# A change to a kernel

A Trainium2 kernel in raw Bass. Each change is traced through the code before it is run; then its result is given, and at the end why.

## The inputs

From the reference program:

~~~python
kernel_name = 'mk_gnn_preln_d2_gnn_r8_378f46'
~~~

The reference program's inputs, by name, type and shape:

~~~text
x: float32 [6250, 128]
src: int32 [200000]
dst: int32 [200000]
edge_attr_128: float32 [200000, 128]
L0_gnn_msg_W1: float32 [384, 128]
L0_gnn_msg_b1: float32 [128]
L0_gnn_msg_W2: float32 [128, 128]
L0_gnn_msg_b2: float32 [128]
L0_gnn_upd_W1: float32 [256, 128]
L0_gnn_upd_b1: float32 [128]
L0_gnn_upd_W2: float32 [128, 128]
L0_gnn_upd_b2: float32 [128]
L0_gnn_ln_gamma: float32 [128]
L0_gnn_ln_beta: float32 [128]
L1_gnn_W_l: float32 [128, 128]
L1_gnn_b_l: float32 [128]
L1_gnn_W_r: float32 [128, 128]
L1_gnn_b_r: float32 [128]
L1_gnn_att: float32 [4, 32]
L1_gnn_bias: float32 [128]
~~~

## The kernel

This version passes the check below. Parts that the changes do not touch are left out, as marked.

~~~python
from contextlib import ExitStack
import concourse.bass as bass
from concourse import mybir
F32 = mybir.dt.float32
BF16 = mybir.dt.bfloat16
I32 = mybir.dt.int32
I16 = mybir.dt.int16
ALU = mybir.AluOpType
ACT = mybir.ActivationFunctionType
P = 128
J = 4
EG = P * J
W = 32
H = 4
U = 8
NTB = 7
HALF = NTB * P // 2
BIG = 1.0e30
# ... lines 19 to 23 left out
SLOPE = 0.2
# ... lines 25 to 29 left out
def hold(eng, sem, count):
    if isinstance(count, int) and count <= 0:
        return
    eng.wait_ge(sem, count)
    if not isinstance(count, int):
        eng.sem_inc(GATES[str(eng.engine)], 1)
# ... lines 36 to 41 left out
        rnd = rnd - 1
# ... lines 43 to 47 left out
    for rnd in range(min(peel, full)):
# ... lines 49 to 55 left out
        last = full if rest else full - 1
# ... lines 57 to 68 left out
def gnn_program(nc, t):
    N = t["x"].shape[0]
    E = t["src"].shape[0]
# ... lines 72 to 76 left out
    NR = -(-E // (EG * U))
    G = NR * U
    NBLK = -(-G // P)
    while G % NBLK:
        NBLK += 1
    GB = G // NBLK
    LAST = N - (N // P) * P
# ... lines 84 to 86 left out
    k.NR, k.G, k.NBLK, k.GB, k.LAST = NR, G, NBLK, GB, LAST
    k.groups = -(-E // EG)
    k.tiles = -(-N // P)
# ... lines 90 to 93 left out
    with ExitStack() as ctx:
# ... lines 95 to 103 left out
        k.tab_l = dram("tab_l", [NP, P], F32)
        k.tab_r = dram("tab_r", [NP, P], F32)
        k.tab_r3 = dram("tab_r3", [NP, 3, P], BF16)
        k.tab_es = dram("tab_es", [H, NP], F32)
        k.dst_rows = dram("dst_rows", [G, EG], I16)
        k.X = sb("X", [P, NT, P], F32)
        k.HT = sb("HT", [P, NP + LEAD * P], F32)
        k.acc = sb("acc", [P, 2, NP], F32)
# ... lines 112 to 120 left out
        k.ident = sb("ident", [P, P], F32)
        k.ones = sb("ones", [P, P], F32)
# ... lines 123 to 135 left out
        k.eps = sb("eps", [P, 1], F32)
# ... lines 137 to 139 left out
        k.u1 = sb("u1", [P, 2, P], F32)
        k.u2 = sb("u2", [P, P], F32)
        k.wl = sb("wl", [P, P], F32)
        k.wr = sb("wr", [P, P], F32)
        k.wlr = sb("wlr", [P, 2, P], F32)
        k.w2u = sb("w2u", [P, P], F32)
        k.b2u = sb("b2u", [P, 1], F32)
        k.wsum = sb("wsum", [P, P], F32)
        k.ub2_bc = sb("ub2_bc", [P, P], F32)
# ... lines 149 to 151 left out
        k.gamma_bc = sb("gamma_bc", [P, P], F32)
        k.beta_bc = sb("beta_bc", [P, P], F32)
        k.blr_bc = sb("blr_bc", [P, 2, P], F32)
        k.ub1 = sb("ub1", [P, 1], F32)
        k.bl = sb("bl", [P, 1], F32)
        k.br = sb("br", [P, 1], F32)
        k.blr = sb("blr", [P, 1], F32)
        k.bias = sb("bias", [P, 1], F32)
# ... lines 160 to 162 left out
        k.att_wn = sb("att_wn", [P, P], F32)
        k.bank = [ctx.enter_context(nc.psum_tensor(f"bank{i}", [P, 512], F32)) for i in range(8)]
# ... lines 165 to 192 left out
def prelude(nc, t, k, ctx, sems, ring, xn, at, r1, spare, stats):
    E, G, GB, NBLK, NT = k.E, k.G, k.GB, k.NBLK, k.NT
# ... lines 195 to 226 left out
    def tiles(c):
        return slice(c * CH, c * CH + size(c))
    def wide(c):
        return slice(0, size(c) * P)
    def loaded(c):
        return next(n for n in range(len(cuts) - 1) if cuts[n + 1] > c * CH)
    n_x = [16 * ((min(b, nt) > a) + (bool(k.LAST) and a <= nt < b)) for a, b in zip(cuts, cuts[1:])]
    n_rows = 16 * (sum(1 for b in range(NBLK) if full > b * GB) + bool(rest))
# ... lines 235 to 338 left out
    def first_scalar(act):
# ... lines 340 to 342 left out
        for n in range(NC + 3):
# ... lines 344 to 351 left out
            if 0 <= n - 1 < NC:
# ... lines 353 to 355 left out
                for q in range(min(size(c), CH - 1)):
                    i = c * CH + q
                    last = act.activation(xn[c % 2][:, q, :], k.X[:, i, :], ACT.Identity, scale=rs[:, i:i + 1],
                                          bias=nm[:, i:i + 1])
# ... lines 360 to 375 left out
    def first_gpsimd(pool):
# ... lines 377 to 399 left out
        def scale(c):
# ... lines 401 to 491 left out
    def first_vector(dve, idx_ready):
        links = [0]
        def link(ins):
            links[0] += 1
            ins.then_inc(s["s_chain"], 1)
            dve.wait_ge(s["s_chain"], links[0])
# ... lines 498 to 506 left out
        for n in range(steps):
# ... lines 508 to 539 left out
            if 0 <= n - 1 < NC:
# ... lines 541 to 543 left out
                dve.scalar_tensor_tensor(out=nm[:, tiles(c)], in0=mv[:, tiles(c), 0], scalar=-1.0, in1=rs[:, tiles(c)],
                                         op0=ALU.mult, op1=ALU.mult).then_inc(s["a_nm"], 1)
# ... lines 546 to 596 left out
        for c in range(2):
            dve.wait_ge(s["a_bp"], c + 1)
            dve.tensor_tensor(bt[c][:, 0:early(c), :],
                              p_ab[c][:, 0:early(c) * P].rearrange("p (t d) -> p t d", d=P),
                              k.b1_bc[:].unsqueeze(1).to_broadcast([P, early(c), P]), ALU.add).then_inc(s["a_b"], 1)
        for c in range(2):
            dve.wait_ge(s["a_hi"], c + 1)
            dve.tensor_tensor(r1[c][:, 0:early(c), :], bt[c][:, 0:early(c), :], b3[c][:, 0:early(c), 0, :],
                              ALU.subtract).then_inc(s["a_r"], 1)
        for c in range(2):
            dve.wait_ge(s["a_mid"], c + 1)
            dve.tensor_tensor(b3[c][:, 0:early(c), 2, :], r1[c][:, 0:early(c), :], b3[c][:, 0:early(c), 1, :],
                              ALU.subtract).then_inc(s["a_lo"], 1)
# ... lines 610 to 633 left out
def stage_indices(dve, k, r, g, half):
    dve.tensor_copy(r.idx[half][:], k.src_t[:, bass.ds(g, U // 2), :]).then_inc(r.s_idx, 1)
def gather_rounds(pool, k, r, table, s_freed):
    def body(rnd, slots, _):
        for u in slots:
            g = rnd * U + u
            half, i = u // (U // 2), u % (U // 2)
# ... lines 641 to 652 left out
        self.groups = -(-k.E // EG)
# ... lines 654 to 661 left out
class Chain:
    def __init__(self, eng, sem, size, step):
        self.eng, self.sem, self.size, self.step, self.n = eng, sem, size, step, 0
    def link(self, ins):
        self.n += 1
        assert self.n <= self.size
        ins.then_inc(self.sem, 1)
        hold(self.eng, self.sem, self.step * self.size + self.n)
    def done(self):
# ... lines 671 to 683 left out
def general_hot(dve, k, hot, g, w):
    return dve.scalar_tensor_tensor(
        out=hot[:], in0=k.iota_w[:].unsqueeze(1).to_broadcast([P, J, W]), scalar=k.gen_base[:, bass.ds(w, 1)],
        in1=k.dst_t[:, bass.ds(g, 1), :].rearrange("p a j -> p (a j)").unsqueeze(2).to_broadcast([P, J, W]),
        op0=ALU.add, op1=ALU.is_equal)
def edges_mlp(nc, t, k):
    G, NR = k.G, k.NR
    ea = t["edge_attr_128"]
    full, rest = k.E // EG, k.E % EG
    with ExitStack() as ctx:
        sems = Sems(nc, ctx)
        r = edge_slots(ctx, nc, sems, "m", 2 * U)
# ... lines 696 to 702 stand in the diff
        attr_t = [sb(f"m_attr_t{q}", [P, EG], F32) for q in range(2)]
        hot_t = [sb(f"m_hot_t{q}", [P, EG], BF16) for q in range(2)]
        hot = [sb(f"m_hot{q}", [P, J, W], F32) for q in range(4)]
        pre = [sb(f"m_pre{q}", [P, EG], F32) for q in range(2)]
        hid = [sb(f"m_hid{q}", [P, J, P + 1], F32) for q in range(2)]
        part = [sb(f"m_part{q}", [P, P + 1], F32) for q in range(2)]
        p_attr, p_hid, p_sums = k.bank[0:2], k.bank[2:4], k.bank[4:6]
        p_part = [b[:, 0:P + 1] for b in p_sums]
        p_agg = [b[:, 2 * P:2 * P + 2 * W] for b in p_sums]
        p_t, p_y = k.bank[6], k.bank[7]
        tiles = sb("n_tiles", [P, 10, P], F32)
        hot_wide = hot[0][:].unsqueeze(1).rearrange("p a j w -> p a (j w)")
        tile_v, tile_u, tile_y, tile_t1, tile_hx, tile_zb, tile_zt, tile_r1 = (tiles[:, n] for n in range(8))
        tile_h, tile_hb, tile_ht, tile_b, tile_br, tile_t2 = tile_v, tile_v, tile_u, tile_y, tile_t1, tile_hx
        tile_rows = tiles[:, 8:10]
        tile_b3 = sb("n_b3", [P, 3, P], BF16)
        first_sync, store_early, first_scalar, first_gpsimd, first_tensor, first_vector = prelude(
            nc, t, k, ctx, sems, r.ring, [b[:].rearrange("p (t d) -> p t d", d=P) for b in attr_t],
            [b[:].rearrange("p (t d) -> p t d", d=P) for b in pre],
            [hid[1][:, :, 0:P], hot_wide],
            tiles[:].rearrange("p n d -> p (n d)"),
            hid[0][:].rearrange("p j d -> p (j d)")[:, 0:6 * k.NT])
        tile_r3 = sb("n_r3", [P, 3, P], BF16)
# ... lines 726 to 733 stand in the diff
            return bass.ds(b * P, P)
        def x_tile(b):
            return k.X[:, bass.ds(b, 1), :].rearrange("p a d -> p (a d)")
        def summed(b):
            return min((b + 1) * U + LATE, k.groups) if isinstance(b, int) else (b + 1) * U + LATE
        def lead(rnd):
            return None if isinstance(rnd, int) and rnd >= k.groups // U else rnd
        def pe_tile(pe, rnd, u):
            b, c, d = tile(rnd, 2), tile(rnd, 3), lead(rnd)
            if u == 4 and d is not None:
                hold(pe, s["n_hb"], d + 1)
                hold(pe, s["n_bb"], d)
                if b is not None:
                    hold(pe, s["n_ys"], b + 1)
                pe.matmul(p_y[:, 0:P], lhsT=tile_hb, rhs=k.w1[:, 1, :], start=True, stop=True).then_inc(s["n_bp"], 1)
            if u == 7 and d is not None:
                hold(pe, s["n_bb"], d + 1)
            if u == 0 and b is not None:
                hold(pe, s["m_agg"], summed(b))
                hold(pe, s["n_zb"], b)
                pe.matmul(p_t[:, 0:P], lhsT=k.u1[:, 0, :], rhs=k.HT[:, cols(b)], start=True, stop=False)
                pe.matmul(p_t[:, 0:P], lhsT=k.w2u[:], rhs=k.acc[:, 0, cols(b)], start=False, stop=True
                          ).then_inc(s["n_u"], 1)
            if u == 2 and b is not None:
                hold(pe, s["n_hx"], b + 1)
                hold(pe, s["n_ut"], b + 1)
                pe.matmul(p_y[:, 0:P], lhsT=tile_u, rhs=k.u2[:], start=True, stop=False)
                pe.matmul(p_y[:, 0:P], lhsT=tile_hx, rhs=k.ident[:], is_transpose=True, start=False,
# ... lines 762 to 768 stand in the diff
                hold(pe, s["n_mc"], b)
                pe.transpose(p_t[:, 0:P], tile_h, k.ident[:]).then_inc(s["n_hp"], 1)
            if u == 7 and b is not None:
                hold(pe, s["n_ht"], b + 1)
                pe.matmul(p_t[:, 0:P], lhsT=k.wlr[:, 0, :], rhs=tile_ht, start=True, stop=True)
                pe.matmul(p_t[:, P:2 * P], lhsT=k.wsum[:], rhs=tile_ht, start=True, stop=True)
                pe.matmul(p_y[:, 0:2 * P], lhsT=tile_ht, rhs=k.wlr[:].rearrange("p a d -> p (a d)"), start=True,
                          stop=True).then_inc(s["n_d"], 1)
        def act_tile(act, rnd, u):
            b, c, d = tile(rnd, 2), tile(rnd, 3), lead(rnd)
            if u == 3 and d is not None:
                if b is not None:
                    act.wait_ge(s["n_ut"], b + 1)
                after(act, s["n_bp"], d)
                act.activation(tile_hb, k.HT[:, bass.ds((d + LEAD) * P, P)], ACT.Copy).then_inc(s["n_hb"], 1)
            if u == 6 and d is not None:
                act.wait_ge(s["n_bb"], d + 1)
                after(act, s["n_bst"], 16 * d)
                act.activation(tile_b3[:, 0, :], tile_b, ACT.Copy).then_inc(s["n_bhi"], 1)
            if u == 7 and d is not None:
                act.wait_ge(s["n_br"], d + 1)
                act.activation(tile_b3[:, 1, :], tile_br, ACT.Copy).then_inc(s["n_bmid"], 1)
            if u == 1 and b is not None:
                act.activation(tile_hx, k.HT[:, cols(b)], ACT.Copy).then_inc(s["n_hx"], 1)
            if u == 1 and c is not None:
                act.wait_ge(s["n_d"], c + 1)
                act.activation(k.acc[:, 0, cols(c)], p_t[:, 0:P], ACT.Identity, bias=k.bl[:, 0:1])
                act.activation(tile_zb, p_t[:, P:2 * P], ACT.Identity, bias=k.blr[:, 0:1]).then_inc(s["n_zb"], 1)
                act.wait_ge(s["n_rows"], c + 1)
                after(act, s["n_rout"], 16 * c)
                act.activation(tile_r3[:, 0, :], tile_rows[:, 1, :], ACT.Copy).then_inc(s["n_hi"], 1)
            if u == 3 and c is not None:
                act.wait_ge(s["n_r1"], c + 1)
                act.activation(tile_r3[:, 1, :], tile_r1, ACT.Copy).then_inc(s["n_mid"], 1)
            if u == 4 and b is not None:
                act.wait_ge(s["n_var"], b + 1)
                act.activation(sd[:], mv[:, 1:2], ACT.Sqrt, bias=k.eps[:, 0:1]).then_inc(s["n_sd"], 1)
            if u == 5 and b is not None:
                act.wait_ge(s["n_var2"], b + 1)
                act.activation(sd2[:], mv2[:, 1:2], ACT.Sqrt, bias=k.eps[:, 0:1]).then_inc(s["n_sd2"], 1)
            if u == 5 and c is not None:
                act.wait_ge(s["n_m"], c + 1)
                act.activation(k.HT[:, cols(c)], p_t[:, 0:P], ACT.Copy).then_inc(s["n_mc"], 1)
            if u == 6 and b is not None:
                act.wait_ge(s["n_nm2"], b + 1)
                act.activation(tile_h, x_tile(b), ACT.Relu, scale=rs2[:, 0:1], bias=nm2[:, 0:1]
                               ).then_inc(s["n_h2"], 1)
            if u == 7 and b is not None:
                act.wait_ge(s["n_hp"], b + 1)
                act.activation(tile_ht, p_t[:, 0:P], ACT.Copy).then_inc(s["n_ht"], 1)
        def dve_tile(dve, rnd, u):
            b, c, d = tile(rnd, 2), tile(rnd, 3), lead(rnd)
            if u == 6 and d is not None:
                hold(dve, s["n_bhi"], d + 1)
                dve.tensor_tensor(tile_br, tile_b, tile_b3[:, 0, :], ALU.subtract).then_inc(s["n_br"], 1)
            if u == 7 and d is not None:
                hold(dve, s["n_bmid"], d + 1)
                dve.tensor_tensor(tile_b3[:, 2, :], tile_br, tile_b3[:, 1, :], ALU.subtract).then_inc(s["n_blo"], 1)
            if u == 2 and d is not None:
                dve.tensor_scalar(k.acc[:, :, bass.ds((d + 1) * P, P)], k.ones[:].unsqueeze(1).to_broadcast([P, 2, P]),
                                  0.0, None, ALU.mult).then_inc(s["n_clr"], 1)
            if u == 0 and c is not None:
                hold(dve, s["n_d"], c + 1)
                hold(dve, s["n_lout"], 16 * c)
                dve.tensor_tensor(tile_rows[:], p_y[:, 0:2 * P].rearrange("p (a d) -> p a d", a=2), k.blr_bc[:], ALU.add
                                  ).then_inc(s["n_rows"], 1)
            if u == 1 and b is not None:
                hold(dve, s["n_u"], b + 1)
                dve.scalar_tensor_tensor(out=tile_v, in0=k.acc[:, 1, cols(b)], scalar=k.b2u[:, 0:1], in1=p_t[:, 0:P],
                                         op0=ALU.mult, op1=ALU.add).then_inc(s["n_v"], 1)
                hold(dve, s["n_v"], b + 1)
                dve.tensor_scalar(tile_u, tile_v, k.ub1[:, 0:1], 0.0, ALU.add, ALU.max).then_inc(s["n_ut"], 1)
                dve.tensor_copy(k.acc[:, 1, cols(b)], k.ones[:])
            if u == 1 and c is not None:
                hold(dve, s["n_zb"], c + 1)
                dve.scalar_tensor_tensor(out=tile_zt, in0=tile_zb, scalar=SLOPE, in1=tile_zb, op0=ALU.mult,
                                         op1=ALU.max).then_inc(s["n_zt"], 1)
            if u == 2 and c is not None:
                hold(dve, s["n_hi"], c + 1)
                dve.tensor_tensor(tile_r1, tile_rows[:, 1, :], tile_r3[:, 0, :], ALU.subtract).then_inc(s["n_r1"], 1)
            if u == 3 and b is not None:
                hold(dve, s["n_y"], b + 1)
                dve.tensor_tensor(tile_y, p_y[:, 0:P], k.ub2_bc[:], ALU.add).then_inc(s["n_ys"], 1)
                hold(dve, s["n_ys"], b + 1)
                dve.bn_stats(st[:], tile_y).then_inc(s["n_st"], 1)
                hold(dve, s["n_st"], b + 1)
                dve.bn_aggr(mv[:], st[:]).then_inc(s["n_var"], 1)
                hold(dve, s["n_var"], b + 1)
                dve.scalar_tensor_tensor(out=tile_t1, in0=tile_y, scalar=mv[:, 0:1], in1=k.gamma_bc[:],
                                         op0=ALU.subtract, op1=ALU.mult).then_inc(s["n_t1"], 1)
            if u == 4 and b is not None:
                hold(dve, s["n_sd"], b + 1)
                dve.reciprocal(rs[:], sd[:]).then_inc(s["n_rs"], 1)
                hold(dve, s["n_rs"], b + 1)
                dve.scalar_tensor_tensor(out=tile_t2, in0=tile_t1, scalar=rs[:, 0:1], in1=k.beta_bc[:],
                                         op0=ALU.mult, op1=ALU.add).then_inc(s["n_t2"], 1)
                hold(dve, s["n_t2"], b + 1)
                dve.tensor_tensor(x_tile(b), x_tile(b), tile_t2, ALU.add).then_inc(s["n_x"], 1)
                hold(dve, s["n_x"], b + 1)
                dve.bn_stats(st2[:], x_tile(b)).then_inc(s["n_st2"], 1)
                hold(dve, s["n_st2"], b + 1)
                dve.bn_aggr(mv2[:], st2[:]).then_inc(s["n_var2"], 1)
            if u == 4 and c is not None:
                hold(dve, s["n_mid"], c + 1)
                dve.tensor_tensor(tile_r3[:, 2, :], tile_r1, tile_r3[:, 1, :], ALU.subtract).then_inc(s["n_lo"], 1)
            if u == 5 and b is not None:
                hold(dve, s["n_sd2"], b + 1)
                dve.reciprocal(rs2[:], sd2[:]).then_inc(s["n_rs2"], 1)
                hold(dve, s["n_rs2"], b + 1)
                dve.scalar_tensor_tensor(out=nm2[:], in0=mv2[:, 0:1], scalar=-1.0, in1=rs2[:], op0=ALU.mult,
                                         op1=ALU.mult).then_inc(s["n_nm2"], 1)
            if u == 5 and d is not None:
                hold(dve, s["n_bp"], d + 1)
                dve.tensor_tensor(tile_b, p_y[:, 0:P], k.b1_bc[:], ALU.add).then_inc(s["n_bb"], 1)
        def sp_left(sp, b):
            hold(sp, s["n_rows"], b + 1)
            sp.dma_start(k.tab_l[cols(b), :], tile_rows[:, 0, :]).then_inc(s["n_lout"], 16)
        def sp_right(sp, b):
            hold(sp, s["n_lo"], b + 1)
            sp.dma_start(k.tab_r3[cols(b), :, :], tile_r3[:]).then_inc(s["n_rout"], 16)
        def sp_ahead(sp, d):
# ... lines 890 to 896 stand in the diff
                sp.dma_start(attr[u][0:rest // J, :, :],
                             ea[g * EG:k.E, :].rearrange("(p j) d -> p j d", j=J)).then_inc(r.s_in[u], 16)
            else:
                sp.dma_start(attr[u][:], ea[bass.ds(g * EG, EG), :].rearrange("(p j) d -> p j d", j=J)
                             ).then_inc(r.s_in[u], 16)
            sp.dma_start(r.row[u][:], k.dst_rows[bass.ds(g, 1), :].to_broadcast([P, EG])).then_inc(r.s_in[u], 16)
        def load_targets(sp, g, u):
            n0 = sp.value_load(k.base_i[0:1, bass.ds(g, 1)], min_val=0, max_val=k.NP - W)
            sp.dma_start(r.win[u][:], k.tab_b3[bass.ds(n0, W), :, :].rearrange("w c d -> (w c) d")
                         ).then_inc(r.s_in[u], 16)
        n_in = 16 * 3
        gen = General(sems, k, "x", "in idx got attrp attr hp chain sum h hot aggp acc")
# ... lines 909 to 911 left out
        pre_b, pre_a, hid_g, hot_g = pre[0], pre[1], hid[0], hot[0]
# ... lines 913 to 949 left out
        def general_scalar(act):
            def group(g):
                hold(act, x["attrp"], g + 1)
                act.activation(attr_t[0][:], p_attr[0][:], ACT.Copy).then_inc(x["attr"], 1)
                hold(act, x["sum"], g + 1)
                act.activation(hid_g[:, :, 0:P], pre_b[:].rearrange("p (j d) -> p j d", d=P), ACT.Relu).then_inc(x["h"], 1)
            gen.each_group(act, group)
        def general_vector(dve):
            def group(g):
# ... lines 959 to 965 left out
                def window(w, step):
                    general_hot(dve, k, hot_g, g, w).then_inc(x["hot"], 1)
                    hold(dve, x["aggp"], step + 1)
                    cols = k.acc[:, :, bass.ds(w * W, W)]
                    dve.tensor_tensor(cols, cols, p_sums[0][:, 0:2 * W].rearrange("p (c w) -> p c w", c=2), ALU.add
                                      ).then_inc(x["acc"], 1)
# ... lines 972 to 974 left out
        with nc.Block() as block:
            @block.sync
            def _(sp):
                first_sync(sp)
                sp.wait_ge(k.s_flag, 1)
                with sp.If(is_fast(sp, k)):
                    def body(rnd, slots, _):
# ... lines 982 to 988 left out
                        for u in slots:
                            g = rnd * U + u
                            hold(sp, s["m_hp"], g + 1 - U)
                            load_edges(sp, g, u)
                            if u == 0:
                                if not (isinstance(rnd, int) and rnd < 2):
                                    sp_ahead(sp, rnd - 2)
                                    hold(sp, s["n_bst"], 16 * (rnd - 2))
                            load_targets(sp, g, u)
                            if not (isinstance(rnd, int) and rnd < 4):
                                if u == 2:
                                    sp_left(sp, rnd - 4)
# ... lines 1001 to 1012 stand in the diff
            @block.gpsimd
            def _(pool):
                first_gpsimd(pool)
                with pool.If(is_fast(pool, k)):
                    gather_rounds(pool, k, r, k.tab_a, s["m_sum"])
                with pool.Else():
                    general_gpsimd(pool)
            @block.tensor
            def _(pe):
                first_tensor(pe)
                with pe.If(is_fast(pe, k)):
                    def body(rnd, slots, tail):
                        for u in slots:
# ... lines 1026 to 1032 left out
                            if at := before(rnd, u, 1, tail):
# ... lines 1034 to 1043 left out
                                last.then_inc(s["m_hp"], 1)
                            if at := before(rnd, u, 2, tail):
                                g, q = at[0] * U + at[1], at[1]
                                hold(pe, s["m_h"], g + 1)
                                hold(pe, s["m_agg"], g - 1)
                                for j in range(J):
                                    last = pe.matmul(p_sums[q % 2][j * W:(j + 1) * W, 0:P + 1], lhsT=hot[q % 4][:, j, :],
                                                     rhs=hid[q % 2][:, j, :], start=True, stop=True,
                                                     tile_position=(0, j * W))
                                last.then_inc(s["m_partp"], 1)
                            if at := before(rnd, u, 3, tail):
                                g, q = at[0] * U + at[1], at[1]
                                hold(pe, s["m_part"], g + 1)
                                pe.matmul(p_agg[q % 2][:, 0:W], lhsT=part[q % 2][:, 0:P], rhs=k.diag_w[:],
                                          start=True, stop=True)
                                pe.matmul(p_agg[q % 2][:, W:2 * W], lhsT=part[q % 2][:, P:P + 1].to_broadcast([P, P]),
                                          rhs=k.diag_w[:], start=True, stop=True).then_inc(s["m_aggp"], 1)
                            if not tail:
                                pe_tile(pe, rnd, u)
# ... lines 1063 to 1068 stand in the diff
            @block.scalar
            def _(act):
                first_scalar(act)
                with act.If(is_fast(act, k)):
                    act.wait_ge(s["m_ones"], 1)
                    def body(rnd, slots, tail):
                        for u in slots:
                            if not tail:
# ... lines 1077 to 1079 left out
                                after(act, s["m_hp"], g - 1)
                                act.activation(attr_t[u % 2][:], p_attr[u % 2][:], ACT.Copy).then_inc(s["m_attr"], 1)
                            if at := before(rnd, u, 1, tail):
                                g, q = at[0] * U + at[1], at[1]
                                after(act, s["m_sum"], g + 1)
                                after(act, s["m_partp"], g - 1)
                                act.activation(hid[q % 2][:, :, 0:P], pre[q % 2][:].rearrange("p (j d) -> p j d", d=P),
                                               ACT.Relu).then_inc(s["m_h"], 1)
                            if at := before(rnd, u, 2, tail):
                                g, q = at[0] * U + at[1], at[1]
                                after(act, s["m_partp"], g + 1)
                                after(act, s["m_aggp"], g - 1)
                                act.activation(part[q % 2][:], p_part[q % 2], ACT.Copy
                                               ).then_inc(s["m_part"], 1)
# ... lines 1094 to 1099 stand in the diff
            def _(dve):
                def idx_ready(dve):
                    for half in range(2):
                        stage_indices(dve, k, r, half * (U // 2), half)
                first_vector(dve, idx_ready)
                for q in range(2):
                    last = dve.memset(hid[q][:, :, P:P + 1], 1.0)
                last.then_inc(s["m_ones"], 1)
                with dve.If(is_fast(dve, k)):
                    def body(rnd, slots, tail):
                        for u in slots:
                            if not tail:
                                g = rnd * U + u
                                hold(dve, r.s_in[u], n_in * (rnd + 1))
                                hold(dve, s["m_hp"], g - 1)
# ... lines 1115 to 1117 left out
                                dve.scalar_tensor_tensor(
# ... lines 1119 to 1121 left out
                                    .to_broadcast([P, J, W]), op0=ALU.add, op1=ALU.is_equal).then_inc(s["m_masks"], 1)
                            if at := before(rnd, u, 1, tail):
# ... lines 1124 to 1127 left out
                                dve.tensor_tensor(pre[q % 2][:], p_hid[q % 2][:],
                                                  r.got[q][:].rearrange("p j d -> p (j d)"), ALU.add).then_inc(s["m_sum"], 1)
                                if q % (U // 2) == U // 2 - 1:
                                    stage_indices(dve, k, r, g + 1 + U // 2, q // (U // 2))
                            if at := before(rnd, u, 3, tail):
# ... lines 1133 to 1135 left out
                                if u == 3 and not tail and lead(rnd) is not None:
                                    hold(dve, s["n_clr"], rnd + 1)
                                hold(dve, s["m_agg"], g)
                                dve.tensor_tensor(k.acc[:, :, bass.ds(n0, W)], k.acc[:, :, bass.ds(n0, W)],
                                                  p_agg[q % 2].rearrange("p (c w) -> p c w", c=2),
                                                  ALU.add).then_inc(s["m_agg"], 1)
                            if not tail:
                                dve_tile(dve, rnd, u)
# ... lines 1144 to 1149 stand in the diff
        sems.clear()
def nodes_middle(nc, t, k, sems):
    N2 = NTB * P
    halves = [slice(0, HALF), slice(HALF, N2)]
    with ExitStack() as ctx:
        s = sems.named("b_aggp b_agg b_up b_u b_updp b_y b_yt b_st b_var b_sd b_rs b_nm b_yn b_g b_bt b_x b_st2 "
                       "b_var2 b_sd2 b_rs2 b_nm2 b_h2 b_h2p b_h2t b_xp b_xr b_xl b_kept b_zb b_z b_esp b_es b_rp "
                       "b_lp b_lrow b_rrow b_hi b_r b_mid b_lo b_out")
        def sb(name, shape, dt=F32):
# ... lines 1159 to 1185 left out
        def both(buf, first):
# ... lines 1187 to 1189 left out
        with nc.Block() as block:
# ... lines 1191 to 1248 left out
            def _(act):
                with act.If(is_slow(act, k)):
                    def body(_, at_):
# ... lines 1252 to 1257 left out
                        if j is not None:
                            hold(act, s["b_var"], j + 1)
                            act.activation(sd[:], mv[:, :, 1], ACT.Sqrt, bias=k.eps[:, 0:1]).then_inc(s["b_sd"], 1)
# ... lines 1261 to 1265 left out
                        if j is not None:
                            hold(act, s["b_nm"], j + 1)
                            for q in range(NTB):
                                last = act.activation(yn[:, q, :], tile_of(2, q), ACT.Identity, scale=rs[:, q:q + 1],
                                                      bias=nm[:, q:q + 1])
                            last.then_inc(s["b_yn"], 1)
                        if l is not None:
                            hold(act, s["b_xp"], l + 1)
                            hold(act, s["b_kept"], l)
                            for b, cols in enumerate(halves):
                                last = act.activation(xrt[:, cols], k.bank[6 + b][:, 0:HALF], ACT.Identity,
                                                      bias=k.br[:, 0:1])
                            last.then_inc(s["b_xr"], 1)
                            for b, cols in enumerate(halves):
                                last = act.activation(xlt[:, cols], k.bank[4 + b][:, 0:HALF], ACT.Identity,
                                                      bias=k.bl[:, 0:1])
                            last.then_inc(s["b_xl"], 1)
                        if j is not None:
                            hold(act, s["b_var2"], j + 1)
                            act.activation(sd2[:], mv2[:, :, 1], ACT.Sqrt, bias=k.eps[:, 0:1]).then_inc(s["b_sd2"], 1)
# ... lines 1286 to 1291 left out
                        if j is not None:
                            hold(act, s["b_nm2"], j + 1)
                            hold(act, s["b_h2p"], j)
                            for q in range(NTB):
                                last = act.activation(h2[:, q, :], k.X[:, bass.ds(j * NTB + q, 1), :], ACT.Relu,
                                                      scale=rs2[:, q:q + 1], bias=nm2[:, q:q + 1])
# ... lines 1298 to 1401 left out
def edges_attention(nc, t, k, sems):
    G, NR = k.G, k.NR
    with ExitStack() as ctx:
# ... lines 1405 to 1438 left out
        def act_den(act, b, done=0):
# ... lines 1440 to 1514 left out
        def general_tensor(pe):
            def group(g):
                hold(pe, y["got"], 16 * 2 * J * (g + 1))
                for j in range(J):
                    for v in range(2):
                        last = pe.matmul(p_z[0][:, j * P:(j + 1) * P], lhsT=got[v][:, j, :], rhs=k.ident[:],
                                         is_transpose=True, start=(v == 0), stop=(v == 1))
# ... lines 1522 to 1626 left out
        with nc.Block() as block:
# ... lines 1628 to 1653 left out
            def _(pe):
                with pe.If(is_fast(pe, k)):
                    def body(rnd, slots, tail):
                        for u in slots:
# ... lines 1658 to 1665 left out
                            if at := before(rnd, u, 1, tail):
# ... lines 1667 to 1671 left out
                                for j in range(J):
# ... lines 1673 to 1675 left out
                                    last = pe.matmul(p_z[q % 2][:, e], lhsT=r.got[q][:, j, :], rhs=k.ident[:],
                                                     is_transpose=True, start=False, stop=True)
# ... lines 1678 to 1707 left out
            def _(act):
                act.wait_ge(s["t_tiny"], 1)
                with act.If(is_fast(act, k)):
                    def body(rnd, slots, tail):
                        for u in slots:
# ... lines 1713 to 1724 left out
                            if at := before(rnd, u, 3, tail):
# ... lines 1726 to 1728 left out
                                act.activation(a_row[q % 2][:], logit[q % 2][:], ACT.Exp, scale=-1.0,
                                               bias=den_max[q % 4][:, 1:2], accum_out=den_max[q % 4][:, 0:1]
# ... lines 1731 to 1736 left out
                            if at := before(rnd, u, 1, tail):
# ... lines 1738 to 1740 left out
                                act.activation(pen[q % 4][:], hot_t[q % 2][:], ACT.Identity, bias=big[:, 0:1],
                                               scale=-BIG).then_inc(s["t_pen"], 1)
# ... lines 1743 to 1755 left out
            def _(dve):
                dve.memset(tiny[:], TINY).then_inc(s["t_tiny"], 1)
                with dve.If(is_fast(dve, k)):
# ... lines 1759 to 1761 left out
                    def body(rnd, slots, tail):
                        for u in slots:
# ... lines 1764 to 1781 left out
                            if at := before(rnd, u, 3, tail):
# ... lines 1783 to 1786 left out
                                dve.tensor_tensor_reduce(out=logit[q % 2][:], in0=p_e[q % 2][:], in1=pen[q % 4][:],
                                                         scale=1.0, scalar=3.0e38, op0=ALU.add, op1=ALU.min,
# ... lines 1789 to 1858 left out
~~~

## The check

Each version is built for the chip and then run in the instruction-level simulator with its race detector on. The run must end, and the outputs must be finite and agree with the reference within bounds. A version can fail by a data race, a semaphore race, a deadlock, NaN or inf, wrong values, a read of memory that it has not written, or a refusal by the build. The simulator fills memory that was never written with NaN and refuses most reads of bytes that still belong to an earlier tile. The race detector takes semaphore waits and drains, with what follows from them, as order. Queue order serves between TensorE's matmuls and transposes, except in the row-tile case below; on another engine it does not order a compute instruction's write after an earlier compute instruction's read, whatever the distance. It also counts as data races, when nothing orders them, two engines on one PSUM bank and 32-partition quadrant, reads included; two matmuls from different row tiles of one tiling mode into one bank and quadrant; and two Pool instructions in which different Q7 cores both read or both write the same 16 partitions, the cores being counted from each operand's start partition. A wait on an engine's compute instruction covers its earlier compute instructions. Most reads of SBUF or PSUM bytes last written under another tensor's name are refused, padding included.

## Change 1, to the kernel above

~~~diff
--- before.py
+++ after.py
@@ -696,7 +696,7 @@
         s = sems.named("m_masks m_ones m_attrp m_attr m_hp m_sum m_h m_partp m_part m_aggp m_agg "
                        "n_hx n_u n_v n_ut n_y n_ys n_st n_var n_t1 n_sd n_rs n_t2 n_x n_st2 n_var2 n_sd2 n_rs2 n_nm2 n_h2 "
                        "n_hp n_ht n_d n_zb n_rows n_hi n_zt n_m n_mc n_r1 n_mid n_lo n_lout n_rout n_hb n_bp n_bb n_bhi "
-                       "n_br n_bmid n_blo n_bst n_clr")
+                       "n_br n_bmid n_blo n_bst n_clr n_dt n_al")
         def sb(name, shape, dt):
             return ctx.enter_context(nc.sbuf_tensor(name, shape, dt))
         attr = [r.ring[:, U + u] for u in range(U)]
@@ -726,8 +726,137 @@
         st, st2 = sb("n_st", [P, 6], F32), sb("n_st2", [P, 6], F32)
         mv, mv2 = sb("n_mv", [P, 2], F32), sb("n_mv2", [P, 2], F32)
         sd, sd2, rs, rs2, nm2 = (sb("n_" + n, [P, 1], F32) for n in ("sd", "sd2", "rs", "rs2", "nm2"))
+        alone = k.tiles - 2
+        both = slice(alone * P, k.tiles * P)
+        pair_v, pair_u = (pre[0][:, n * 2 * P:(n + 1) * 2 * P] for n in range(2))
+        pair_hx, pair_ht = (pre[1][:, n * 2 * P:(n + 1) * 2 * P] for n in range(2))
+        pair_y, pair_t1 = (hid[0][:, 2 * n:2 * n + 2, 0:P] for n in range(2))
+        pair_t2, pair_h = (hid[1][:, 2 * n:2 * n + 2, 0:P] for n in range(2))
+        pair_rows = attr_t[0][:].rearrange("p (t a d) -> p t a d", t=2, a=2)
+        pair_zb, pair_zt = (attr_t[1][:, n * 2 * P:(n + 1) * 2 * P] for n in range(2))
+        pair_r1 = tiles[:, 6:8]
+        pair_r3 = attr[0].bitcast(BF16).rearrange("p j d -> p (j d)")[:, 0:6 * P].rearrange("p (t c d) -> p t c d", t=2, c=3)
+        small = hot[0][:].rearrange("p j w -> p (j w)")
+        pair_st, pair_st2 = (small[:, n * 12:(n + 1) * 12].rearrange("p (t n) -> p t n", t=2) for n in range(2))
+        pair_mv, pair_mv2 = (small[:, 24 + n * 4:28 + n * 4].rearrange("p (t n) -> p t n", t=2) for n in range(2))
+        pair_sd, pair_sd2, pair_rs, pair_rs2, pair_nm2 = (small[:, 32 + n * 2:34 + n * 2] for n in range(5))
+        pair_x = k.X[:, alone:k.tiles, :]
+        def half(q):
+            return slice(q * P, (q + 1) * P)
+        def pe_pair(pe):
+            pe.wait_ge(s["m_agg"], k.groups)
+            pe.wait_ge(s["n_mc"], alone)
+            pe.wait_ge(s["n_rows"], alone)
+            pe.matmul(p_t[:, 0:2 * P], lhsT=k.u1[:, 0, :], rhs=k.HT[:, both], start=True, stop=False)
+            pe.matmul(p_t[:, 0:2 * P], lhsT=k.w2u[:], rhs=k.acc[:, 0, both], start=False, stop=True
+                      ).then_inc(s["n_u"], 1)
+            pe.wait_ge(s["n_hx"], alone + 1)
+            pe.wait_ge(s["n_ut"], alone + 1)
+            for q in range(2):
+                pe.matmul(p_y[:, half(q)], lhsT=pair_u[:, half(q)], rhs=k.u2[:], start=True, stop=False)
+                last = pe.matmul(p_y[:, half(q)], lhsT=pair_hx[:, half(q)], rhs=k.ident[:], is_transpose=True,
+                                 start=False, stop=True)
+            last.then_inc(s["n_y"], 1)
+            pe.wait_ge(s["n_h2"], alone + 1)
+            for q in range(2):
+                last = pe.transpose(p_t[:, half(q)], pair_h[:, q, :], k.ident[:])
+            last.then_inc(s["n_hp"], 1)
+            pe.wait_ge(s["n_ht"], alone + 1)
+            for q in range(2):
+                last = pe.matmul(p_y[:, q * 2 * P:(q + 1) * 2 * P], lhsT=pair_ht[:, half(q)],
+                                 rhs=k.wlr[:].rearrange("p a d -> p (a d)"), start=True, stop=True)
+            last.then_inc(s["n_d"], 1)
+            pe.matmul(p_t[:, 0:2 * P], lhsT=k.wlr[:, 0, :], rhs=pair_ht, start=True, stop=True)
+            pe.matmul(p_t[:, 2 * P:4 * P], lhsT=k.wsum[:], rhs=pair_ht, start=True, stop=True).then_inc(s["n_dt"], 1)
+            pe.wait_ge(s["n_zt"], alone + 1)
+            pe.matmul(p_t[:, 0:2 * P], lhsT=k.att_wn[:], rhs=pair_zt, start=True, stop=True).then_inc(s["n_m"], 1)
+        def act_pair(act):
+            act.wait_ge(s["m_sum"], k.groups)
+            act.activation(pair_hx, k.HT[:, both], ACT.Copy).then_inc(s["n_hx"], 1)
+            act.wait_ge(s["n_var"], alone + 1)
+            act.activation(pair_sd, pair_mv[:, :, 1], ACT.Sqrt, bias=k.eps[:, 0:1]).then_inc(s["n_sd"], 1)
+            act.wait_ge(s["n_var2"], alone + 1)
+            act.activation(pair_sd2, pair_mv2[:, :, 1], ACT.Sqrt, bias=k.eps[:, 0:1]).then_inc(s["n_sd2"], 1)
+            act.wait_ge(s["n_nm2"], alone + 1)
+            for q in range(2):
+                last = act.activation(pair_h[:, q, :], pair_x[:, q, :], ACT.Relu, scale=pair_rs2[:, q:q + 1],
+                                      bias=pair_nm2[:, q:q + 1])
+            last.then_inc(s["n_h2"], 1)
+            act.wait_ge(s["n_hp"], alone + 1)
+            act.activation(pair_ht, p_t[:, 0:2 * P], ACT.Copy).then_inc(s["n_ht"], 1)
+            act.wait_ge(s["n_dt"], 1)
+            act.activation(pair_zb, p_t[:, 2 * P:4 * P], ACT.Identity, bias=k.blr[:, 0:1]).then_inc(s["n_zb"], 1)
+            act.activation(k.acc[:, 0, both], p_t[:, 0:2 * P], ACT.Identity, bias=k.bl[:, 0:1]).then_inc(s["n_al"], 1)
+            act.wait_ge(s["n_rows"], alone + 1)
+            act.activation(pair_r3[:, :, 0, :], pair_rows[:, :, 1, :], ACT.Copy).then_inc(s["n_hi"], 1)
+            act.wait_ge(s["n_r1"], alone + 1)
+            act.activation(pair_r3[:, :, 1, :], pair_r1, ACT.Copy).then_inc(s["n_mid"], 1)
+            act.wait_ge(s["n_m"], alone + 1)
+            act.activation(k.HT[:, both], p_t[:, 0:2 * P], ACT.Copy).then_inc(s["n_mc"], 1)
+        def dve_pair(dve):
+            def link(ins, done):
+                ins.then_inc(s[done], 1)
+                dve.wait_ge(s[done], alone + 1)
+            def wide(vec):
+                return vec[:].unsqueeze(1).to_broadcast([P, 2, P])
+            dve.wait_ge(s["n_u"], alone + 1)
+            dve.wait_ge(s["m_h"], k.groups)
+            link(dve.scalar_tensor_tensor(out=pair_v, in0=k.acc[:, 1, both], scalar=k.b2u[:, 0:1], in1=p_t[:, 0:2 * P],
+                                          op0=ALU.mult, op1=ALU.add), "n_v")
+            dve.tensor_scalar(pair_u, pair_v, k.ub1[:, 0:1], 0.0, ALU.add, ALU.max).then_inc(s["n_ut"], 1)
+            dve.tensor_copy(k.acc[:, 1, both].rearrange("p (t d) -> p t d", d=P), wide(k.ones))
+            dve.wait_ge(s["n_y"], alone + 1)
+            dve.wait_ge(s["m_partp"], k.groups)
+            link(dve.tensor_tensor(pair_y, p_y[:, 0:2 * P].rearrange("p (t d) -> p t d", d=P), wide(k.ub2_bc), ALU.add),
+                 "n_ys")
+            for q in range(2):
+                last = dve.bn_stats(pair_st[:, q, :], pair_y[:, q, :])
+            link(last, "n_st")
+            for q in range(2):
+                last = dve.bn_aggr(pair_mv[:, q, :], pair_st[:, q, :])
+            link(last, "n_var")
+            for q in range(2):
+                last = dve.scalar_tensor_tensor(out=pair_t1[:, q, :], in0=pair_y[:, q, :], scalar=pair_mv[:, q, 0:1],
+                                                in1=k.gamma_bc[:], op0=ALU.subtract, op1=ALU.mult)
+            last.then_inc(s["n_t1"], 1)
+            dve.wait_ge(s["n_sd"], alone + 1)
+            link(dve.reciprocal(pair_rs, pair_sd), "n_rs")
+            dve.wait_ge(s["n_t1"], alone + 1)
+            for q in range(2):
+                last = dve.scalar_tensor_tensor(out=pair_t2[:, q, :], in0=pair_t1[:, q, :], scalar=pair_rs[:, q:q + 1],
+                                                in1=k.beta_bc[:], op0=ALU.mult, op1=ALU.add)
+            link(last, "n_t2")
+            link(dve.tensor_tensor(pair_x, pair_x, pair_t2, ALU.add), "n_x")
+            for q in range(2):
+                last = dve.bn_stats(pair_st2[:, q, :], pair_x[:, q, :])
+            link(last, "n_st2")
+            for q in range(2):
+                last = dve.bn_aggr(pair_mv2[:, q, :], pair_st2[:, q, :])
+            link(last, "n_var2")
+            dve.wait_ge(s["n_sd2"], alone + 1)
+            link(dve.reciprocal(pair_rs2, pair_sd2), "n_rs2")
+            dve.scalar_tensor_tensor(out=pair_nm2, in0=pair_mv2[:, :, 0], scalar=-1.0, in1=pair_rs2, op0=ALU.mult,
+                                     op1=ALU.mult).then_inc(s["n_nm2"], 1)
+            dve.wait_ge(s["n_d"], alone + 1)
+            dve.wait_ge(s["m_hp"], k.groups)
+            dve.tensor_tensor(pair_rows, p_y[:].rearrange("p (t a d) -> p t a d", t=2, a=2),
+                              k.blr_bc[:].unsqueeze(1).to_broadcast([P, 2, 2, P]), ALU.add).then_inc(s["n_rows"], 1)
+            dve.wait_ge(s["n_zb"], alone + 1)
+            dve.scalar_tensor_tensor(out=pair_zt, in0=pair_zb, scalar=SLOPE, in1=pair_zb, op0=ALU.mult, op1=ALU.max
+                                     ).then_inc(s["n_zt"], 1)
+            dve.wait_ge(s["n_hi"], alone + 1)
+            dve.tensor_tensor(pair_r1, pair_rows[:, :, 1, :], pair_r3[:, :, 0, :], ALU.subtract).then_inc(s["n_r1"], 1)
+            dve.wait_ge(s["n_mid"], alone + 1)
+            dve.tensor_tensor(pair_r3[:, :, 2, :], pair_r1, pair_r3[:, :, 1, :], ALU.subtract).then_inc(s["n_lo"], 1)
+        def sp_pair(sp):
+            sp.wait_ge(s["n_rows"], alone + 1)
+            sp.dma_start(k.tab_l[both, :].rearrange("(t p) d -> p t d", p=P), pair_rows[:, :, 0, :]
+                         ).then_inc(s["n_lout"], 16)
+            sp.wait_ge(s["n_lo"], alone + 1)
+            sp.dma_start(k.tab_r3[both, :, :].rearrange("(t p) c d -> p t c d", p=P), pair_r3
+                         ).then_inc(s["n_rout"], 16)
         def tile(rnd, lag):
-            if isinstance(rnd, int) and not 0 <= rnd - lag < k.tiles:
+            if isinstance(rnd, int) and not 0 <= rnd - lag < alone:
                 return None
             return rnd - lag
         def cols(b):
@@ -762,7 +891,7 @@
                           stop=True).then_inc(s["n_y"], 1)
             if u == 3 and c is not None:
                 hold(pe, s["n_zt"], c + 1)
-                hold(pe, s["n_v"], min(c + 2, k.tiles) if isinstance(c, int) else c + 2)
+                hold(pe, s["n_v"], min(c + 2, alone) if isinstance(c, int) else c + 2)
                 pe.matmul(p_t[:, 0:P], lhsT=k.att_wn[:], rhs=tile_zt, start=True, stop=True).then_inc(s["n_m"], 1)
             if u == 6 and b is not None:
                 hold(pe, s["n_h2"], b + 1)
@@ -890,7 +1019,7 @@
             hold(sp, s["n_blo"], d + 1)
             sp.dma_start(k.tab_b3[bass.ds((d + LEAD) * P, P), :, :], tile_b3[:]).then_inc(s["n_bst"], 16)
         def rest_slots():
-            for v in range(NR * U - 1, (k.tiles + 4) * U):
+            for v in range(NR * U - 1, (alone + 3) * U):
                 yield v // U, v % U
         def load_edges(sp, g, u):
             if isinstance(g, int) and g == full:
@@ -1001,12 +1130,13 @@
                                 if u == 6:
                                     sp_right(sp, rnd - 4)
                     rounds(sp, k.groups, body, 0, 4)
-                    for b in range(NR - 4, k.tiles):
+                    for b in range(NR - 4, alone):
                         sp_left(sp, b)
                         sp_right(sp, b)
+                    sp_pair(sp)
                     sp.wait_ge(s["n_bst"], 16 * (k.groups // U - 1))
-                    sp.wait_ge(s["n_lout"], 16 * k.tiles)
-                    sp.wait_ge(s["n_rout"], 16 * k.tiles)
+                    sp.wait_ge(s["n_lout"], 16 * (alone + 1))
+                    sp.wait_ge(s["n_rout"], 16 * (alone + 1))
                 with sp.Else():
                     k.general_rows[2](sp)
                     general_sync(sp)
@@ -1063,6 +1193,7 @@
                     rounds(pe, k.groups, body, 3, 3)
                     for rnd, u in rest_slots():
                         pe_tile(pe, rnd, u)
+                    pe_pair(pe)
                 with pe.Else():
                     k.general_rows[0](pe)
                     general_tensor(pe)
@@ -1094,6 +1225,7 @@
                     rounds(act, k.groups, body, 2, 4)
                     for rnd, u in rest_slots():
                         act_tile(act, rnd, u)
+                    act_pair(act)
                 with act.Else():
                     general_scalar(act)
             @block.vector
@@ -1144,6 +1276,7 @@
                     rounds(dve, k.groups, body, 3, 4)
                     for rnd, u in rest_slots():
                         dve_tile(dve, rnd, u)
+                    dve_pair(dve)
                 with dve.Else():
                     k.general_rows[1](dve)
                     general_vector(dve)
~~~

### Trace

1. The diff, hunk by hunk.
 - `sems.named` gains `n_dt` and `n_al`.
 - The large hunk sets `alone = k.tiles - 2` and `both`. It defines pair views over `pre`, `hid`, `attr_t`, `tiles[:, 6:8]`, `attr[0]` and `hot[0]`, then `pe_pair`, `act_pair`, `dve_pair` and `sp_pair`. These use `p_t` (bank 6), `p_y` (bank 7), `k.X`, `k.HT` and `k.acc`. `tile()` is now bounded by `alone`.
 - `pe_tile` u == 3: the `n_v` bound becomes `alone`.
 - `rest_slots` ends at `(alone + 3) * U`.
 - The SP tail stops at `alone`, calls `sp_pair`, and its final waits become `16 * (alone + 1)`.
 - PE, ACT and DVE each call their pair function after the rest slots.

2. Loop bounds. Does the shorter `rest_slots` drop work? The last single tile is alone-1. As `c` (lag 3) it runs in round alone+2, and `(alone + 3) * U` excludes only rounds from alone+3 on, so all eight slots of that tile run. Each single tile increments each per-tile semaphore once. That leaves it at `alone` for compute and 16·alone for the stores. The pair adds one, so waits for `alone + 1` and `16 * (alone + 1)` are reachable. With c = alone-1, `min(c + 2, alone)` is `alone`, which the single tiles supply, so PE does not wait there for the pair.

3. Reused SBUF.
 - `pair_v` and `pair_u` lie in `pre[0]`. DVE first does `dve.wait_ge(s["m_h"], k.groups)`, which covers the ACT reads of `pre`.
 - `pair_hx` in `pre[1]` is written by ACT after `m_sum >= groups`, which covers the DVE writes. ACT's own earlier reads are covered through `m_partp`, which PE raises after holding `m_h`; the body of `after` is left out.
 - `pair_y` and `pair_t1` in `hid[0]`, and `small` in `hot[0]`, follow `dve.wait_ge(s["m_partp"], k.groups)`, so PE has read the old contents. `pair_h` in `hid[1]` follows `n_nm2`, which comes later still.
 - `pair_rows` in `attr_t[0]` follows `m_hp >= groups`. `pair_zb` in `attr_t[1]` follows `n_dt`, a PE instruction behind every `m_hp` one.
 - `pair_r3` needs 768 bf16 per partition of the 1024 that `attr[0]` holds. ACT writes it after PE's use of the ring. All views keep their tensor's name.

4. Operands. `p_y[:]` read as 2 by 2 by 128 is 512 fp32, one full bank. DVE takes only one tensor from PSUM in each of the new instructions. The scalars are `[P, 1]` views. Matmul outputs are at most 256 columns each and stay inside a bank. Nothing here is refused on the printed lines.

5. Entry to the banks. `pe.wait_ge(s["n_mc"], alone)` covers ACT's last single-tile read of `p_t`, and with it ACT's earlier ones. `pe.wait_ge(s["n_rows"], alone)` covers DVE's last single-tile read of `p_y`. It also covers DVE's earlier `n_v` read of `p_t`. Closed.

6. Accumulate bits in `p_y`. Could the second half's `start=True` damage the first? The Trainium skill (PSUM) says a first matmul clears bits over the whole bank, not data. Half 0 has received both its matmul and its transpose before half 1 starts, so nothing later has to accumulate onto half 0. The two `p_t` matmuls of `n_u` share columns and run in order. Closed.

7. DVE chain. `n_v`, `n_ys`, `n_st`, `n_var`, `n_rs`, `n_t2`, `n_x`, `n_st2`, `n_var2` and `n_rs2` are each followed by a wait through `link`, and `n_t1` is waited for before `pair_t2`. `pair_u` and the `ones` copy follow `link(..., "n_v")`, so overwriting `acc[:, 1, both]` comes after its read. `pair_nm2` is consumed by ACT after `n_nm2`. Closed.

8. Bank 6 in the middle of the pair.
 - DVE reads `p_t[:, 0:2P]` for `n_v`. PE's transposes into `p_t` wait for `n_h2`, far behind `n_v`: ordered.
 - ACT reads the transposes into `pair_ht`, incrementing `n_ht`. PE waits `n_ht >= alone + 1` before overwriting `p_t`: ordered.
 - PE writes `p_t[:, 0:2P]` and `p_t[:, 2P:4P]`, then increments `n_dt`. ACT waits for it: ordered.

9. Bank 6 at the end of the pair. ACT issues, in this order:
 `act.activation(pair_zb, p_t[:, 2 * P:4 * P], ...).then_inc(s["n_zb"], 1)`
 `act.activation(k.acc[:, 0, both], p_t[:, 0:2 * P], ...).then_inc(s["n_al"], 1)`
 PE's next write is `pe.matmul(p_t[:, 0:2 * P], lhsT=k.att_wn[:], rhs=pair_zt, ...)`, behind only `pe.wait_ge(s["n_zt"], alone + 1)`. Is the second ACT read finished by then?
 `n_zt` comes from DVE's `pair_zt`, which waits `n_zb >= alone + 1`. That value is reached when the first activation completes. A wait on an ACT instruction covers its earlier ones, but the `acc` read is the later one.

10. Looking for another path. Before `n_zt`, DVE's other waits in `dve_pair` are on PE increments (among them `n_d` and `m_hp`), its own increments and older ACT increments; none reaches `n_al`. In PE's queue, nothing between the `n_dt` matmul and the `n_m` matmul waits except on `n_zt`. `n_al` is named and incremented, and no printed line of the pair waits for it.
 The single-tile code has the opposite order: `act.activation(k.acc[:, 0, cols(c)], p_t[:, 0:P], ...)` comes first, then the `tile_zb` activation carrying `n_zb`. There `n_zb` covers both reads; here the swap loses that cover.
 So ACT's read of bank 6, columns 0 to 255, and PE's write of the same columns are unordered. The Trainium skill (PSUM) also makes a TensorE write beside a ScalarE read in one bank and quadrant a collision, whatever the columns.

11. Remaining places. `p_y` for `n_d`: the DVE read for `n_ys` precedes `n_nm2`, `n_h2`, `n_hp` and `n_ht`: ordered. `HT[:, both]` is rewritten by ACT after `n_m`, behind PE's read of it. `pair_r1` over `tiles[:, 6:8]` is written after `n_hi`, behind the single tiles' last uses. `sp_pair` waits for `n_rows` and `n_lo`, and the final totals count every store.

12. Weighing. Bounds, counts, aliases and operands close. One fault remains: PE's `n_m` matmul overwrites `p_t[:, 0:2P]` with no order after ACT's `n_al` activation that reads it. A detector that goes by waits should see it on every schedule, since no chain of waits exists. No deadlock or build refusal was found ahead of it. The forecast is a data race on PSUM bank 6.

Verdict before the run: it fails with a data race (chance of passing: 4 in 100).

### Result

The version failed with a data race.

~~~text
PsumBankConflict: PSUM bank conflict (core 0): PE WRITE(bank6) and the earlier Activation READ(bank6) both use PSUM bank 6, partitions 0-31, and nothing orders them: the earlier instruction is Activation instruction #1877 and engine PE is only synchronized with Activation instructions through #1876.
Prior Instruction I-4084 : ACT Activation out=[dt.float32@acc_set+6016:[[12608, 128], [1, 256]]] in=[dt.float32@bank6_set:[[512, 128], [1, 256]], dt.float32@bl_set:[[1, 128], [1, 1]], 1, 0] func=ActivationFunctionType.Identity  update:S[n_al]++1
Current Instruction I-3147 :  PE Matmult wait:S[n_zt]>=48 out=[dt.float32@bank6_set:[[512, 128], [1, 256]]] in=[dt.float32@m_attr_t1_set+256:[[512, 128], [1, 256]], dt.float32@att_wn_set:[[128, 128], [1, 128]]] start_tensor_calc=True stop_tensor_calc=True tile_size=(128, 128) tile_position=(0, 0)  update:S[n_m]++1
~~~

## Trying a fix

Steps 9 and 10 of the trace found this fault. Activation #1877, which updates `n_al`, is the `acc` read of bank 6. PE's `n_m` matmul waits only for `n_zt` >= 48, which reaches #1876, the `pair_zb` activation. PE needs a wait for `n_al`, incremented once.

~~~diff
--- before.py
+++ after.py
@@ -770,4 +770,5 @@
             pe.matmul(p_t[:, 2 * P:4 * P], lhsT=k.wsum[:], rhs=pair_ht, start=True, stop=True).then_inc(s["n_dt"], 1)
             pe.wait_ge(s["n_zt"], alone + 1)
+            pe.wait_ge(s["n_al"], 1)
             pe.matmul(p_t[:, 0:2 * P], lhsT=k.att_wn[:], rhs=pair_zt, start=True, stop=True).then_inc(s["n_m"], 1)
         def act_pair(act):
~~~

The added wait puts the activation's read of bank 6 before the `n_m` matmul's write. Only `act_pair` increments `n_al`, once, so the count 1 is reachable. That activation waits for `n_dt` and nothing that follows `n_m`, so no cycle of waits arises. The buffers and the other bank reads close on the printed lines. The remaining risk is a second race that the stop at this one hid, or a left-out line, and it looks small. Chance of passing: 93 in 100.

The patched version passed the check.

The run confirms that waiting for `n_al` orders the reported pair and that no second fault stops the check; the patched version was not run on a chip. It cures the fault and gives up only the unsafe overlap of that read with the matmul. Issuing the `acc` activation before `pair_zb` is another place to mend. The forecast's "close on the printed lines" is too strong: the buffers rest partly on `after` and PE's `attr` reads, both left out.

## Why change 1 failed

The deciding rule is the check's: a wait on an engine's compute instruction covers that instruction and its earlier compute instructions, not later ones.

Before the change, the single-tile code read `p_t` into `k.acc` first, and the later `tile_zb` activation raised `n_zb`, so the way through `n_zt` covered both reads.

A chip is exposed too: the PSUM page of the Trainium skill says a TensorE write overlapping a ScalarE read in one bank and quadrant raises `PSUM_COLLISION` and mostly gives the reader wrong data. Whether the two overlap in time on a chip is not run.

The trace in hindsight. Steps 9 and 10 decided it, and they hold.

Step 3 rested partly on left-out lines: the body of `after` and PE's reads of the `attr` ring. The patched version keeps those accesses unchanged, and its pass settles them for the simulator only. The same pass settles the counts of step 2 and the bank entries and middle of steps 5 and 8 there. The trace named no second fault, and the run showed none.

To carry over. When a batched copy of a code path swaps two reads of one buffer or PSUM bank on an engine, check that the waits before the next overwrite still cover the later read, through its own increment or that of a later compute instruction or drain on the engine; an incremented semaphore that nothing waits for is worth following.
